# A change to a kernel

A Trainium2 kernel in raw Bass. Each change is traced through the code before it is run; then its result is given, and at the end why.

## The inputs

From the reference program:

~~~python
kernel_name = 'mk_perceiver_d2_seqx_r8_6b68b2'
~~~

The reference program's inputs, by name, type and shape:

~~~text
x: float32 [32, 64, 128]
ctx_768: float32 [32, 128, 96]
mask_BxS2_bf1: bool [32, 128]
L0_xattn_Wq: float32 [128, 1024]
L0_xattn_Wk: float32 [96, 1024]
L0_xattn_Wv: float32 [96, 1024]
L0_xattn_Wo: float32 [1024, 128]
L0_xattn_bo: float32 [128]
L0_attn_A_log: float32 [128, 16]
L0_attn_Dp: float32 [128]
L0_attn_W_xproj: float32 [128, 160]
L0_attn_b_xproj: float32 [160]
L0_attn_W_out: float32 [128, 128]
L0_attn_b_out: float32 [128]
L0_ffn_Wr: float32 [8, 128]
L0_ffn_A: float32 [8, 64, 128]
L0_ffn_Bw: float32 [8, 128, 64]
L1_xattn_Wq: float32 [128, 128]
L1_xattn_Wk: float32 [96, 128]
L1_xattn_Wv: float32 [96, 128]
L1_xattn_Wo: float32 [128, 128]
L1_attn_W: float32 [128, 384]
L1_ffn_q_node_w: float32 [15, 128]
L1_ffn_q_node_b: float32 [15]
L1_ffn_q_w1: float32 [16, 128, 64]
L1_ffn_q_b1: float32 [16, 64]
L1_ffn_q_w2: float32 [16, 64, 128]
L1_ffn_q_b2: float32 [16, 128]
L1_ffn_k_node_w: float32 [15, 128]
L1_ffn_k_node_b: float32 [15]
L1_ffn_k_w1: float32 [16, 128, 64]
L1_ffn_k_b1: float32 [16, 64]
L1_ffn_k_w2: float32 [16, 64, 128]
L1_ffn_k_b2: float32 [16, 128]
L1_ffn_v_node_w: float32 [15, 128]
L1_ffn_v_node_b: float32 [15]
L1_ffn_v_w1: float32 [16, 128, 64]
L1_ffn_v_b1: float32 [16, 64]
L1_ffn_v_w2: float32 [16, 64, 128]
L1_ffn_v_b2: float32 [16, 128]
~~~

## The kernel

This version passes the check below. Parts that the changes do not touch are left out, as marked.

~~~python
from contextlib import ExitStack
import numpy as np
import concourse.bass as bass
from concourse import mybir
F32 = mybir.dt.float32
BF16 = mybir.dt.bfloat16
U8 = mybir.dt.uint8
ALU = mybir.AluOpType
ACT = mybir.ActivationFunctionType
AX = mybir.AxisListType
P = 128
EPS = 1e-5
BIG = 1e30
MASK_NEG = -9000000000000000.0
STOP = 99
def wait(eng, sem, value):
    if isinstance(value, int) and value <= 0:
        return
    eng.wait_ge(sem, value)
def build(nc, A, out):
    B, S, D = 32, 64, 128
    KEYS, CD = 128, 96
    H = 16
    T = B * S // P
    CH = 4
    CT = T // CH
    CW = CT * P
    NS = 16
    E, R = 8, 64
    LV, LW = 16, 64
    NB = LV * LW // P
    NN = 15
    XA_SCALE = (64 ** -0.5, 8 ** -0.5)
    D_SCALE = float(D) ** -0.5
    def own_tiles(k):
        return CT if k == 0 else CT - 1
    def tiles_before(k, c, rest=False):
        return sum((CT - own_tiles(m) if rest else own_tiles(m)) * (CH if m < k else c) for m in range(k + 1))
    with ExitStack() as ctx:
        def sb(name, shape, dt=F32):
            return ctx.enter_context(nc.sbuf_tensor(name, shape, dt))
        def sem(name):
            return ctx.enter_context(nc.semaphore(name))
        bank = [ctx.enter_context(nc.psum_tensor(f"bank{n}", [P, 1024], F32)) for n in range(4)]
        def ps(n):
            return bank[n // 2][:, 512 * (n % 2):512 * (n % 2) + 512]
# ... lines 47 to 62 left out
        M = sb("M", [P, H, CD])
        N = sb("N", [CD, H, P])
        hmask = sb("hmask", [P, H])
        pool = sb("pool", [P, 17920])
        def at(o, shape, parts=P, dt=F32):
            n = int(np.prod(shape))
            words = n * (2 if dt is BF16 else 4) // 4
            v = pool[0:parts, o:o + words]
            if dt is not F32:
                v = v.bitcast(dt)
            if len(shape) == 2:
                v = v.rearrange("p (a b) -> p a b", b=shape[1])
            elif len(shape) == 3:
                v = v.rearrange("p (a b c) -> p a b c", b=shape[1], c=shape[2])
            return v
        qmT = [at(2048 * n, (2, H, S)) for n in range(2)]
        OT = [at(4096 + 2048 * n, (H, P), CD) for n in range(2)]
        prob = [at(8192 + 1024 * n, (8, KEYS)) for n in range(2)]
        PT = [at(10240 + 1024 * n, (8, P)) for n in range(2)]
# ... lines 82 to 96 left out
        wqT = at(8192, (H, P), 64)
        wkT = at(10240, (H, CD), 64)
        wvT = at(11776, (H, CD), 64)
        wo = at(13312, (H, P), 64)
        wx = sb("wx", [P, 160])
        wout = sb("wout", [P, P])
        bx = sb("bx", [P, 1])
        bbc = sb("bbc", [32, 1])
        alog = sb("alog", [P, NS])
        amin = sb("amin", [P, NS])
        dp = sb("dp", [P, 1])
        ddp = sb("ddp", [P, P])
        delta = at(0, (2048,))
        du = at(2048, (2048,))
        abar = [at(4096 + 2048 * n, (2048,)) for n in range(2)]
        bxs = [at(8192 + 512 * n, (512,)) for n in range(2)]
        hs = [at(9216 + 512 * n, (512,)) for n in range(2)]
        hc = [at(10240 + 512 * n, (512,)) for n in range(2)]
        tmp = [at(11264 + 512 * n, (512,)) for n in range(4)]
        yT = at(13312, (2048,))
        bcs = at(15360, (2048,), 96, BF16)
        bcf = at(16384, (512,), 32)
        bcr = at(16896, (512,), 32)
        bselb = sb("bselb", [96, 32, P], BF16)
        wrT = sb("wrT", [P, E])
        aT = at(0, (E * R // P, P))
        bw = at(512, (E * R // P, D))
        midT = [at(1024 + 2048 * n, (4, CW)) for n in range(2)]
        lg = sb("lg", [B, E])
        gt = sb("gt", [B, E, E])
        eq = sb("eq", [B, E, E])
        tri = sb("tri", [B, E, E])
        rank = sb("rank", [B, E])
        lmx = sb("lmx", [B, 2])
        gate = sb("gate", [B, E])
        gT = sb("gT", [E, B])
        esel = sb("esel", [E, 4, P])
        gx = sb("gx", [P, 4, B])
# ... lines 135 to 165 left out
        def S_(name):
            if name not in names:
                names[name] = sem(name)
            return names[name]
        phases = [0] * 5
        def end_phase(eng, k):
            phases[k] += 1
            eng.drain().then_inc(s_phase, 1)
            eng.wait_ge(s_phase, 5 * phases[k])
        def pt_bank(layer, hh):
            return ps(6 if layer and hh else 4)
# ... lines 177 to 203 left out
                def load(b, n):
                    if layer == 0:
                        src = A["ctx"][:, bass.ds(b, 1), :].rearrange("p a c -> p (a c)")
                        sp.dma_start(cx[:, n, :], src).then_inc(cx_in[n], 16)
                    else:
                        sp.dma_start(cxT[:, n, :], A["ctxT"][:, bass.ds(b * KEYS, KEYS)]).then_inc(cx_in[n], 16)
# ... lines 210 to 217 left out
            def stop():
                sp.wait_ge(ld["scan"], 112); sp.wait_ge(ld["tree"], 320); sp.wait_ge(ld["l1x"], 64); sp.wait_ge(ld["moe"], 16)
                sp.dma_start(out, x[:]).then_inc(s_out, 16)
                sp.wait_ge(s_out, 16)
# ... lines 222 to 240 left out
        def _(g):
# ... lines 242 to 279 left out
            def layernorm(k):
                g.wait_ge(S_("ln_r"), k + 1)
                for c in range(CH):
                    g.wait_ge(S_("ln_ev"), CH * k + c + 1)
                    for m in range(own_tiles(k), CT):
                        t = CT * c + m
                        g.tensor_scalar(xn[:, c % 2, m, :], x[:, t, :], mean[:, t:t + 1], rstd[:, t:t + 1],
                                        ALU.subtract, ALU.mult).then_inc(S_("ln_xng"), 1)
            def normalise(layer):
                recip, done = S_(f"xa_recip{layer}"), S_(f"xa_prob{layer}")
                g.sem_inc(done, 2)
                with g.Fori(0, T) as t:
                    for u in range(2):
                        g.wait_ge(recip, 2 * t + u + 1)
                        g.tensor_tensor(prob[u], prob[u], rs[:, u, :, None].broadcast_to([P, 8, KEYS]),
                                        ALU.mult).then_inc(done, 1)
            phases[1] += 1
            g.wait_ge(s_phase, 5)
            normalise(0)
            end_phase(g, 1)
            if STOP == 0: return
            layernorm(1)
            for n in range(NS):
                g.wait_ge(S_("sc_abar0"), n + 1)
                g.memset(abar[n % 2][:, 0:2048:S], 0.0).then_inc(S_("sc_abar"), 1)
            end_phase(g, 1)
            if STOP == 1: return
            layernorm(2)
            end_phase(g, 1)
            if STOP == 2: return
            layernorm(3)
            normalise(1)
            end_phase(g, 1)
            if STOP == 3: return
            layernorm(4)
            g.memset(pd, 0.0).then_inc(S_("pd_zero"), 1)
            g.memset(keep, 1.0).then_inc(S_("g3"), 1)
            g.wait_ge(S_("g3"), 1)
            for u in range(2):
                ku = keep[64 * u:64 * u + 64, :]
# ... lines 320 to 328 left out
        def _(pe):
            def norm_transposes(k):
                if k == 0:
                    pe.wait_ge(S_("consts"), 4)
                for c in range(CH):
                    pe.wait_ge(S_("ln_ev"), CH * k + c + 1)
                    for m in range(CT):
                        if m < own_tiles(k):
                            pe.wait_ge(S_("ln_xn"), tiles_before(k, c) + m + 1)
                        else:
                            pe.wait_ge(S_("ln_xng"), tiles_before(k, c, rest=True) + m - own_tiles(k) + 1)
                        tr = pe.transpose(ps(c % 2)[:, P * m:P * m + P], xn[:, c % 2, m, :], ident[:])
                    tr.then_inc(S_("ln_tr"), 1)
            def turns(layer, tb, u, hh):
                if tb is None:
                    return
                b = 2 * tb + u
                if hh == 0:
                    pe.wait_ge(S_(f"xa_prob{layer}"), b + 3)
                pe.wait_ge(S_(f"xa_ptev{layer}"), 2 * b + hh + 1)
                for j in range(4):
                    mm = pe.transpose(pt_bank(layer, hh)[:, P * j:P * j + P], prob[u][:, 4 * hh + j, :], ident[:])
                mm.then_inc(S_(f"xa_pt{layer}"), 1)
# ... lines 352 to 368 left out
                    def queries(c):
                        if tq is None:
                            return
                        wait(pe, q_out, 4 * tq + c)
                        for h in range(4):
                            mm = pe.matmul(ps(6)[0:CD, P * h:P * h + P], M[:, 4 * c + h, :],
                                           xnT[:, bass.ds(tq * P, P)], start=True, stop=True)
                        mm.then_inc(S_("xa_q0"), 1)
# ... lines 377 to 389 left out
                    def values(u, hh):
                        if tb is None:
                            return
                        b = 2 * tb + u
                        slot = 2 * (1 - f) + u
                        if hh == 0:
                            pe.wait_ge(cx_in[slot], 16 * group[0] + 16)
                        pe.wait_ge(S_("xa_ptev0"), 2 * b + hh + 2)
                        pe.wait_ge(S_("xa_oev0"), 2 * b + hh + 1)
                        pe.matmul(ps(5)[0:CD, :], cx[:, slot, :], PT[u][:, 4 * hh:4 * hh + 4, :],
                                  start=True, stop=True).then_inc(S_("xa_o0"), 1)
                    def project():
                        if tb is None:
                            return
                        pe.wait_ge(S_("xa_add0"), tb + 1)
                        pe.wait_ge(S_("xa_oev0"), 4 * tb + 4)
                        pe.matmul(ps(7)[:, 0:P], ones[:], rows[:, 0:P], start=True, stop=False)
                        for h in range(H):
                            if h == H // 2:
                                pe.wait_ge(S_("xa_oev0"), 4 * tb + 5)
                            mm = pe.matmul(ps(7)[:, 0:P], OT[1 - f][:, h, :], N[:, h, :], start=False, stop=(h == H - 1))
                        mm.then_inc(S_("xa_y0"), 1)
# ... lines 412 to 431 left out
            def xattn1():
                pe.wait_ge(ld["l1x"], 16 * 4)
                for c in range(8):
                    if c >= 2:
                        pe.wait_ge(S_("xa_kev"), c - 1)
                    pe.matmul(ps(6 + c % 2), wk1[:], ctxT[:, CW * c:CW * c + CW], start=True, stop=True).then_inc(S_("xa_k"), 1)
                pe.wait_ge(S_("xa_kev"), 8)
                pe.wait_ge(S_("xa_mask"), 1)
# ... lines 440 to 443 left out
                    def queries():
                        if tq is None:
                            return
                        wait(pe, S_("xa_add1"), tq - 1)
                        wait(pe, S_("xa_qev1"), tq)
                        pe.matmul(ps(7)[:, P:2 * P], wq1[:], xnT[:, bass.ds(tq * P, P)], start=True, stop=True).then_inc(S_("xa_q1"), 1)
# ... lines 450 to 463 left out
                    def project_values(u):
                        if tb is None:
                            return
                        slot = 2 * (1 - f) + u
                        pe.wait_ge(cx_in[slot], 16 * (B // 4) + 16 * group[0] + 16)
                        pe.wait_ge(S_("xa_oev1"), 2 * tb + u + 1)
                        pe.matmul(ps(5)[:, 0:P], cxT[:, slot, :], wv1[:], start=True, stop=True).then_inc(S_("xa_v1"), 1)
                    def values(u):
                        if tb is None:
                            return
                        b = 2 * tb + u
                        pe.wait_ge(S_("xa_vev1"), b + 1)
                        pe.wait_ge(S_("xa_ptev1"), 2 * b + 4)
                        for g in range(4):
                            mm = pe.matmul(ps(5)[32 * g:32 * g + 32, 0:4 * S], vs[:, u, 32 * g:32 * g + 32],
                                           PT[u][:, 2 * g:2 * g + 2, :], start=True, stop=True)
                        mm.then_inc(S_("xa_o1"), 1)
                    def project():
                        if tb is None:
                            return
                        pe.wait_ge(S_("xa_add1"), tb + 1)
                        pe.wait_ge(S_("xa_oev1"), 2 * tb + 3)
                        if tq is not None:
                            pe.wait_ge(S_("xa_qev1"), tq + 1)
                        for m in range(4):
                            mm = pe.matmul(ps(7)[:, 0:P], Om[1 - f][:, m, :], wo1[:], start=(m == 0), stop=(m == 3))
                        mm.then_inc(S_("xa_y1"), 1)
# ... lines 491 to 510 left out
            end_phase(pe, 2)
            if STOP == -1: return
            xattn0()
            end_phase(pe, 2)
            if STOP == 0: return
            norm_transposes(1)
            pe.wait_ge(ld["scan"], 16 * 7)
            pe.wait_ge(S_("ln_ev"), 2 * CH + 2)
            pe.wait_ge(S_("ddp"), 1)
            for c in range(CH):
                xc = xnT[:, CW * c:CW * c + CW]
                if c >= 2:
                    pe.wait_ge(S_("sc_d0"), c - 1)
                pe.matmul(ps(c % 2), wx[:, 0:D], xc, start=True, stop=True).then_inc(S_("sc_dp"), 1)
                if c >= 2:
                    pe.wait_ge(S_("sc_bcf"), c - 1)
                pe.matmul(ps(2 + c % 2)[0:32, :], wx[:, D:D + 32], xc, start=True, stop=True).then_inc(S_("sc_bc"), 1)
                pe.matmul(ps(4 + c), ddp[:], xc, start=True, stop=False)
            pe.wait_ge(S_("sc_split"), CH)
            pe.wait_ge(S_("g1"), 10)
            pe.wait_ge(S_("sc_delta"), CH)
            for k in range(4 * NS):
                n, c = divmod(k, 4)
                if k >= 2:
                    pe.wait_ge(S_("sc_bx"), k - 1)
                pe.matmul(ps(k % 2), bselb[:, n, :], bcs[:, CW * c:CW * c + CW], start=True, stop=True).then_inc(S_("sc_b"), 1)
                if k >= 2:
                    pe.wait_ge(S_("sc_hc"), k - 1)
                pe.matmul(ps(2 + k % 2), bselb[:, 16 + n, :], bcs[:, CW * c:CW * c + CW], start=True, stop=True).then_inc(S_("sc_c"), 1)
                if k >= 2:
                    pe.matmul(ps(4 + (k - 2) % 4), ident[:], hc[k % 2], start=False, stop=(k - 2) // 4 == NS - 1).then_inc(S_("sc_acc"), 1)
            for k in range(4 * NS, 4 * NS + 2):
                pe.wait_ge(S_("sc_hc"), k - 1)
                pe.matmul(ps(4 + (k - 2) % 4), ident[:], hc[k % 2], start=False, stop=True).then_inc(S_("sc_acc"), 1)
            for c in range(CH):
                pe.wait_ge(S_("sc_yT"), c + 1)
                for t in range(CT * c, CT * c + CT):
                    o = ps(c)[:, P * (t % CT):P * (t % CT) + P]
                    pe.matmul(o, ones[:], rows[:, P:2 * P], start=True, stop=False)
                    mm = pe.matmul(o, yT[:, P * t:P * t + P], wout[:], start=False, stop=True)
# ... lines 551 to 563 left out
            for c in range(CH):
                for k in range(4):
                    n = 4 * c + k
                    if n >= 2:
                        pe.wait_ge(S_("me_mev"), n - 1)
                    pe.matmul(ps(n % 2), aT[:, k, :], xnT[:, CW * c:CW * c + CW], start=True, stop=True).then_inc(S_("me_m"), 1)
                pe.wait_ge(S_("me_mev"), 4 * c + 4)
                for t in range(CT):
# ... lines 572 to 626 left out
            for c in range(CH):
                pe.matmul(ps(2 + c)[0:96, :], nw[:], xnT[:, CW * c:CW * c + CW], start=True, stop=True).then_inc(S_("tr_sc"), 1)
            for c in range(CH):
                pe.wait_ge(S_("tr_dec"), c + 1)
                pe.matmul(ps(2 + c)[0:96, :], pathb[:], decb[c % 2][:], start=True, stop=True).then_inc(S_("tr_z"), 1)
            pe.wait_ge(S_("tr_sel"), 2 * CH)
            def hidden(g2):
                c, w = divmod(g2, 3)
                r = slice(32 * w, 32 * w + LV)
                for k in range(NB):
                    n = NB * g2 + k
                    if n >= 4:
                        pe.wait_ge(S_("lf_h0" if n % 2 == 0 else "lf_h1"), (n - 4) // 2 + 1)
                    pe.matmul(ps(n % 4), lselb[r, k, :], seln[r, CW * c:CW * c + CW], start=True, stop=False)
                    pe.matmul(ps(n % 4), w1[:, w, P * k:P * k + P], xnT[:, CW * c:CW * c + CW], start=False,
                              stop=True).then_inc(S_("lf_pre"), 1)
# ... lines 643 to 675 left out
        def _(dve):
            def statistics(t):
                tile = bass.ds(t, 1)
                dve.bn_stats(st6[:, tile, :].rearrange("p a b -> p (a b)"),
                             x[:, tile, :].rearrange("p a b -> p (a b)")).then_inc(S_("ln_st"), 1)
            def add_chunk(c, y):
                xt = x[:, CT * c:CT * c + CT, :].rearrange("p a b -> p (a b)")
                dve.tensor_tensor(xt, y, xt, ALU.add).then_inc(S_("x_add"), 1)
                adds[0] += 1
                dve.wait_ge(S_("x_add"), adds[0])
                for t in range(CT * c, CT * c + CT):
                    statistics(t)
            adds = [0]
            def layernorm(k):
                me, ve, mo, vo = (st6[:, :, n] for n in (1, 2, 4, 5))
                dve.wait_ge(S_("ln_st"), T * (k + 1))
                dve.tensor_tensor(lnv[:, 0], me, mo, ALU.subtract).then_inc(S_("ln_a"), 1)
                dve.tensor_tensor(lnv[:, 1], ve, vo, ALU.add).then_inc(S_("ln_a"), 1)
                dve.tensor_tensor(lnv[:, 2], me, mo, ALU.add).then_inc(S_("ln_a"), 1)
                dve.wait_ge(S_("ln_a"), 5 * k + 3)
                dve.tensor_tensor(lnv[:, 0], lnv[:, 0], lnv[:, 0], ALU.mult).then_inc(S_("ln_a"), 1)
                dve.tensor_scalar(mean[:], lnv[:, 2], 0.5, None, ALU.mult).then_inc(S_("ln_a"), 1)
                dve.wait_ge(S_("ln_a"), 5 * k + 5)
                dve.scalar_tensor_tensor(out=lnv[:, 1], in0=lnv[:, 1], scalar=4.0 / D, in1=lnv[:, 0],
                                         op0=ALU.mult, op1=ALU.add).then_inc(S_("ln_mv"), 1)
                dve.wait_ge(S_("ln_std"), k + 1)
                dve.reciprocal(rstd[:], std[:]).then_inc(S_("ln_r"), 1)
                dve.wait_ge(S_("ln_r"), k + 1)
                for c in range(CH):
                    dve.wait_ge(S_("ln_ev"), CH * k + c + 1)
                    for m in range(own_tiles(k)):
                        t = CT * c + m
                        dve.tensor_scalar(xn[:, c % 2, m, :], x[:, t, :], mean[:, t:t + 1], rstd[:, t:t + 1],
                                          ALU.subtract, ALU.mult).then_inc(S_("ln_xn"), 1)
            def xattn(layer):
                n_q, n_o = ((4, 2), (1, 1))[layer]
                def sl(name):
                    return S_(f"xa_{name}{layer}")
                if layer == 0:
                    for c in range(4):
                        dve.wait_ge(S_("xa_m"), c + 1)
                        dve.tensor_scalar(M[:, 4 * c:4 * c + 4, :], ps(c)[:, 0:4 * CD].rearrange("p (a b) -> p a b", b=CD),
                                          XA_SCALE[0], None, ALU.mult).then_inc(S_("xa_w"), 1)
                        dve.wait_ge(S_("xa_n"), c + 1)
                        dve.tensor_copy(N[:, 4 * c:4 * c + 4, :],
                                        ps(4 + c)[0:CD, :].rearrange("p (a b) -> p a b", b=P)).then_inc(S_("xa_w"), 1)
                else:
                    dve.wait_ge(S_("hmask"), 1)
                    dve.tensor_reduce(gmask[:], hmask[:].rearrange("p (g m) -> p m g", m=4), AX.X, ALU.add).then_inc(S_("gmask"), 1)
                    dve.wait_ge(S_("gmask"), 1)
                    dve.tensor_scalar(hmask[:], hmask[:], XA_SCALE[1], None, ALU.mult).then_inc(S_("gmask"), 1)
                    dve.wait_ge(ld["msk"], 16)
                    dve.tensor_scalar(mrow, msk8, -1.0, BIG, ALU.add, ALU.mult).then_inc(S_("xa_mask"), 1)
                    for c in range(0, 8):
                        dve.wait_ge(S_("xa_k"), c + 1)
                        dve.tensor_copy(kTx[:, CW * c:CW * c + CW], ps(6 + c % 2)).then_inc(S_("xa_kev"), 1)
                    dve.wait_ge(S_("gmask"), 2)
                dve.sem_inc(sl("oev"), 1)
                dve.sem_inc(sl("add"), 1)
                def body(tq, ta, tb, f):
                    def queries(c):
                        if tq is None or c >= n_q:
                            return
                        dve.wait_ge(sl("q"), n_q * tq + c + 1)
                        wait(dve, sl("sc"), 2 * tq - 2)
                        if layer == 0:
                            dve.tensor_copy(qmT[1 - f][0:CD, :, 4 * c:4 * c + 4, :].rearrange("p u h t -> p h u t"),
                                            ps(6)[0:CD, :].rearrange("p (h u t) -> p h u t", u=2, t=S)).then_inc(sl("qev"), 1)
                        else:
                            q = ps(7)[:, P:2 * P].rearrange("p (u t) -> p u t", t=S)
                            dve.tensor_tensor(qmT[1 - f], q[:, :, None, :].broadcast_to([P, 2, H, S]),
                                              hmask[:, None, :, None].broadcast_to([P, 2, H, S]), ALU.mult).then_inc(sl("qev"), 1)
                    def maxima(u):
                        if ta is None:
                            return
                        dve.wait_ge(sl("sc"), 2 * ta + u + 1)
                        dve.tensor_reduce(nmx[:, u, :], bank[u][:, :].rearrange("p (j k) -> p j k", k=KEYS), AX.X, ALU.max,
                                          negate=True).then_inc(sl("mx"), 1)
                    def reciprocals(t, u):
                        if t is None:
                            return
                        dve.wait_ge(sl("exp"), 2 * t + u + 3)
                        dve.wait_ge(sl("prob"), 2 * t + u + 1)
                        dve.reciprocal(rs[:, u, :], sm[:, u, :]).then_inc(sl("recip"), 1)
                    def outputs(u, hh):
# ... lines 761 to 769 left out
                        else:
                            dve.tensor_tensor(Om[1 - f][:, :, 64 * u:64 * u + 64],
                                              ps(5)[:, 0:4 * S].rearrange("p (h t) -> p h t", t=S),
                                              gmask[:, :, None].broadcast_to([P, 4, S]), ALU.mult).then_inc(sl("oev"), 1)
                    def own_values(u):
                        if tb is None or layer == 0:
                            return
                        dve.wait_ge(sl("v"), 2 * tb + u + 1)
                        dve.wait_ge(sl("o"), 2 * tb + u + 1)
                        dve.tensor_copy(vs[:, u, :], ps(5)[:, 0:P]).then_inc(sl("vev"), 1)
                    def add():
                        if tb is None:
                            return
                        dve.wait_ge(sl("y"), tb + 3)
                        xt = x[:, bass.ds(tb, 1), :].rearrange("p a b -> p (a b)")
                        dve.tensor_tensor(xt, ps(7)[:, 0:P], xt, ALU.add).then_inc(sl("add"), 1)
                        dve.wait_ge(sl("add"), tb + 2)
                        statistics(tb)
                    if layer == 0:
# ... lines 789 to 795 left out
                    else:
# ... lines 797 to 804 left out
                        outputs(1, 0)
                    add()
                body(0, None, None, 1)
                body(1, 0, None, 0)
# ... lines 809 to 812 left out
                body(None, None, T - 1, 0)
            for c in range(CH):
                dve.wait_ge(ld[f"x{c}"], 16)
                for t in range(CT * c, CT * c + CT):
                    statistics(t)
            layernorm(0)
            end_phase(dve, 3)
            if STOP == -1: return
            xattn(0)
            end_phase(dve, 3)
            if STOP == 0: return
            layernorm(1)
            dve.wait_ge(ld["scan"], 16 * 7)
            dve.tensor_scalar(ddp[:], ident[:], dp[:, 0:1], None, ALU.mult).then_inc(S_("ddp"), 1)
            dve.wait_ge(S_("ln_ev"), 2 * CH + 2)
            for c in range(CH):
                cc = slice(CW * c, CW * c + CW)
                dve.wait_ge(S_("sc_t"), c + 1)
                dve.tensor_scalar(delta[:, cc], ps(c % 2), bx[:, 0:1], 0.0, ALU.add, ALU.max).then_inc(S_("sc_d0"), 1)
                dve.wait_ge(S_("sc_bc"), c + 1)
                if c:
                    dve.wait_ge(S_("sc_sp"), 5 * c)
                dve.tensor_scalar(bcf, ps(2 + c % 2)[0:32, :], bbc[:, 0:1], None, ALU.add).then_inc(S_("sc_bcf"), 1)
                dve.wait_ge(S_("sc_bcf"), c + 1)
                dve.tensor_copy(bcs[0:32, cc], bcf).then_inc(S_("sc_sp"), 1)
                dve.wait_ge(S_("sc_sp"), 5 * c + 1)
                dve.tensor_tensor(bcr, bcf, bcs[0:32, cc], ALU.subtract).then_inc(S_("sc_sp"), 1)
                dve.wait_ge(S_("sc_sp"), 5 * c + 2)
                dve.tensor_copy(bcs[32:64, cc], bcr).then_inc(S_("sc_sp"), 1)
                dve.wait_ge(S_("sc_sp"), 5 * c + 3)
                dve.tensor_copy(bcf, bcs[32:64, cc]).then_inc(S_("sc_sp"), 1)
                dve.wait_ge(S_("sc_sp"), 5 * c + 4)
                dve.tensor_tensor(bcf, bcr, bcf, ALU.subtract).then_inc(S_("sc_sp"), 1)
                dve.wait_ge(S_("sc_sp"), 5 * c + 5)
                dve.tensor_copy(bcs[64:96, cc], bcf).then_inc(S_("sc_split"), 1)
                dve.wait_ge(S_("sc_split"), c + 1)
            for c in range(CH):
                cc = slice(CW * c, CW * c + CW)
                dve.wait_ge(S_("sc_ln"), c + 1)
                dve.wait_ge(S_("sc_d0"), c + 1)
                dve.tensor_tensor(delta[:, cc], delta[:, cc], tmp[c], ALU.add).then_inc(S_("sc_delta"), 1)
                dve.wait_ge(S_("sc_delta"), c + 1)
                dve.tensor_tensor(du[:, cc], delta[:, cc], xnT[:, cc], ALU.mult).then_inc(S_("sc_du"), 1)
            for k in range(4 * NS + 1):
                n, c = divmod(k, 4)
                if k < 4 * NS:
                    cc = slice(CW * c, CW * c + CW)
                    dve.wait_ge(S_("sc_b"), k + 1)
                    if k == 0:
                        dve.wait_ge(S_("sc_du"), CH)
                    dve.tensor_tensor(bxs[k % 2], ps(k % 2), du[:, cc], ALU.mult).then_inc(S_("sc_bx"), 1)
                if k:
                    m = k - 1
                    dve.wait_ge(S_("sc_c"), m + 1)
                    dve.wait_ge(S_("sc_h"), m + 1)
                    if m >= 2:
                        dve.wait_ge(S_("sc_acc"), m - 1)
                    dve.tensor_tensor(hc[m % 2], ps(2 + m % 2), hs[m % 2], ALU.mult).then_inc(S_("sc_hc"), 1)
                if k < 4 * NS:
                    dve.wait_ge(S_("sc_bx"), k + 1)
                    dve.wait_ge(S_("sc_abar"), n + 1)
                    if k >= 2:
                        dve.wait_ge(S_("sc_hc"), k - 1)
                    dve.tensor_tensor_scan(hs[k % 2], abar[n % 2][:, cc], bxs[k % 2], 0.0, ALU.mult, ALU.add).then_inc(S_("sc_h"), 1)
            for c in range(CH):
                dve.wait_ge(S_("sc_out"), c + 1)
                add_chunk(c, ps(c))
            end_phase(dve, 3)
            if STOP == 1: return
            layernorm(2)
            link = [0]
            def chain(ins):
                ins.then_inc(S_("chain"), 1)
                link[0] += 1
                dve.wait_ge(S_("chain"), link[0])
            dve.wait_ge(S_("me_lg"), 1)
            chain(dve.tensor_copy(lg[:], ps(7)[0:B, 0:E]))
            li = lg[:, :, None].broadcast_to([B, E, E])
            lj = lg[:, None, :].broadcast_to([B, E, E])
            chain(dve.tensor_tensor(eq[:], lj, li, ALU.is_equal))
            dve.wait_ge(S_("g1"), 7)
            chain(dve.tensor_tensor(eq[:], eq[:], tri[:], ALU.mult))
            chain(dve.tensor_tensor(gt[:], lj, li, ALU.is_gt))
            chain(dve.tensor_tensor(gt[:], gt[:], eq[:], ALU.add))
            chain(dve.tensor_reduce(rank[:], gt[:], AX.X, ALU.add))
            chain(dve.tensor_scalar(rank[:], rank[:], 1.5, None, ALU.is_lt))
            chain(dve.tensor_reduce(lmx[:, 0:1], lg[:], AX.X, ALU.max))
            chain(dve.tensor_scalar(lg[:], lg[:], lmx[:, 0:1], None, ALU.subtract))
            dve.sem_inc(S_("me_lsub"), 1)
            dve.wait_ge(S_("me_exp"), 1)
            chain(dve.tensor_tensor(gate[:], gate[:], rank[:], ALU.mult))
            chain(dve.tensor_reduce(lmx[:, 1:2], gate[:], AX.X, ALU.add))
            chain(dve.reciprocal(lmx[:, 1:2], lmx[:, 1:2]))
            dve.tensor_scalar(gate[:], gate[:], lmx[:, 1:2], None, ALU.mult).then_inc(S_("me_gate"), 1)
            dve.wait_ge(S_("me_gT"), 1)
            dve.tensor_copy(gT[:], ps(7)[0:E, 64:64 + B]).then_inc(S_("me_gTs"), 1)
            dve.wait_ge(S_("me_gx"), 1)
            chain(dve.tensor_copy(gx[:], ps(7)[:, 128:128 + 4 * B].rearrange("p (k b) -> p k b", b=B)))
            for c in range(CH):
                for k in range(4):
# ... lines 913 to 916 left out
                    dve.tensor_tensor(midT[c % 2][:, k, :].rearrange("p (b s) -> p b s", s=S),
                                      ps(n % 2).rearrange("p (b s) -> p b s", s=S),
                                      gx[:, k, 8 * c:8 * c + 8, None].broadcast_to([P, 8, S]), ALU.mult).then_inc(S_("me_mev"), 1)
            for c in range(CH):
                dve.wait_ge(S_("me_y"), c + 1)
# ... lines 922 to 928 left out
            def attend(k):
                def chunk(c):
                    return slice(8 * c, 8 * c + 8)
# ... lines 932 to 946 left out
                for u in range(2):
                    r = slice(64 * u, 64 * u + 64)
                    dve.tensor_tensor(pd[r, :, 64 * u:64 * u + 64], sc[r], ars[r, :, None].broadcast_to([64, T, S]),
                                      ALU.mult).then_inc(S_("at_p"), 1)
                for c in range(CH):
                    dve.wait_ge(S_("at_y"), CH * k + c + 1)
                    if k == 0:
                        add_chunk(c, ps(6 + c % 2))
                    else:
                        xt = x[:, CT * c:CT * c + CT, :].rearrange("p a b -> p (a b)")
                        dve.tensor_tensor(xt, ps(6 + c % 2), xt, ALU.add).then_inc(S_("x_add"), 1)
            layernorm(4)
            for c in range(CH):
# ... lines 960 to 967 left out
            for c in range(CH + 1):
# ... lines 969 to 974 left out
                if c:
                    cc = slice(CW * (c - 1), CW * c)
                    dve.wait_ge(S_("tr_z"), c)
                    dve.tensor_scalar(selT[:, cc], ps(1 + c)[0:96, :], rights[:, 0:1], None, ALU.is_equal).then_inc(S_("tr_sel"), 1)
                    dve.tensor_scalar(seln[:, cc], ps(1 + c)[0:96, :], rights[:, 0:1], -BIG, ALU.not_equal,
                                      ALU.mult).then_inc(S_("tr_sel"), 1)
            for g2 in range(3 * CH + 1):
                if g2 < 3 * CH:
# ... lines 983 to 989 left out
                if g2:
# ... lines 991 to 994 left out
                    if w < 2:
                        dve.tensor_copy((qT, kT)[w][:, cc], o).then_inc(S_("lf_oev"), 1)
                    else:
                        dve.tensor_copy(v[:, CT * c:CT * c + CT, :], o.rearrange("p (a b) -> p a b", b=D)).then_inc(S_("lf_oev"), 1)
# ... lines 999 to 1005 left out
        def _(act):
            def layernorm(k):
                if k == 0:
                    act.wait_ge(S_("consts"), 4)
                    act.sem_inc(S_("ln_ev"), 2)
                act.activation(warm[:, k:k + 1], epsc[:, 0:1], ACT.Sqrt)
                act.wait_ge(S_("ln_mv"), k + 1)
                act.activation(std[:], lnv[:, 1], ACT.Sqrt, bias=epsc[:, 0:1], scale=0.25).then_inc(S_("ln_std"), 1)
                if k < 5:
                    act.activation(warm[:, 8 + k:9 + k], epsc[:, 0:1], ACT.Exp)
                for c in range(CH):
                    act.wait_ge(S_("ln_tr"), CH * k + c + 1)
                    act.copy(xnT[:, c * CW:c * CW + CW], ps(c % 2)).then_inc(S_("ln_ev"), 1)
            def xattn(layer):
                def sl(name):
                    return S_(f"xa_{name}{layer}")
                act.sem_inc(sl("ptev"), 1 + layer)
                act.sem_inc(sl("exp"), 2)
                def body(ta, tb):
                    def exponentials(u):
                        if ta is None:
                            return
                        b = 2 * ta + u
                        act.wait_ge(sl("mx"), b + 1)
                        wait(act, sl("pt"), 2 * b - 2)
                        for j in range(8):
                            ex = act.activation(prob[u][:, j, :], bank[u][:, P * j:P * j + P], ACT.Exp,
                                                bias=nmx[:, u, j:j + 1], accum_out=sm[:, u, j:j + 1])
                        ex.then_inc(sl("exp"), 1)
                    def turned(u, hh):
                        if tb is None:
                            return
                        b = 2 * tb + u
                        act.wait_ge(sl("pt"), 2 * b + hh + 1)
                        act.wait_ge(sl("o"), (2 * b + hh + 1) if layer == 0 else b + 1)
                        act.copy(PT[u][:, 4 * hh:4 * hh + 4, :],
                                 pt_bank(layer, hh).rearrange("p (j r) -> p j r", r=P)).then_inc(sl("ptev"), 1)
                    turned(0, 0)
# ... lines 1044 to 1053 left out
                body(None, T - 1)
            layernorm(0)
            end_phase(act, 4)
            if STOP == -1: return
            xattn(0)
            end_phase(act, 4)
            if STOP == 0: return
            layernorm(1)
            act.wait_ge(ld["scan"], 16 * 7)
            act.activation(amin[:], alog[:], ACT.Exp).then_inc(S_("sc_a"), 1)
            act.wait_ge(S_("sc_a"), 1)
            act.mul(amin[:], amin[:], -1.0).then_inc(S_("sc_a"), 1)
            for c in range(CH):
                act.wait_ge(S_("sc_dp"), c + 1)
                act.activation(tmp[c], ps(c % 2), ACT.Abs, bias=bx[:, 0:1]).then_inc(S_("sc_t"), 1)
            for c in range(CH):
                act.wait_ge(S_("sc_t"), CH)
                act.activation(tmp[c], tmp[c], ACT.Exp, scale=-1.0).then_inc(S_("sc_e"), 1)
            for c in range(CH):
                act.wait_ge(S_("sc_e"), c + 1)
                act.activation(tmp[c], tmp[c], ACT.Ln, bias=onec[:, 0:1]).then_inc(S_("sc_ln"), 1)
            act.wait_ge(S_("sc_delta"), CH)
            act.wait_ge(S_("sc_a"), 2)
            for n in range(NS):
                if n >= 2:
                    act.wait_ge(S_("sc_h"), 4 * (n - 1))
                act.activation(abar[n % 2], delta, ACT.Exp, scale=amin[:, n:n + 1]).then_inc(S_("sc_abar0"), 1)
            for c in range(CH):
                act.wait_ge(S_("sc_acc"), 4 * (NS - 1) + c + 1)
                act.copy(yT[:, CW * c:CW * c + CW], ps(4 + c)).then_inc(S_("sc_yT"), 1)
            end_phase(act, 4)
            if STOP == 1: return
            layernorm(2)
            act.wait_ge(S_("me_lsub"), 1)
            act.activation(gate[:], lg[:], ACT.Exp).then_inc(S_("me_exp"), 1)
            end_phase(act, 4)
            if STOP == 2: return
            layernorm(3)
            xattn(1)
            end_phase(act, 4)
            if STOP == 3: return
            def attend(k):
                act.wait_ge(S_("at_sub"), k + 1)
                act.activation(sc, sc, ACT.Exp).then_inc(S_("at_exp"), 1)
                for c in range(CH):
                    act.wait_ge(S_("at_pt"), CH * k + c + 1)
                    act.copy(pdT[:, CT * c:CT * c + CT, :], ps(2 + c).rearrange("p (a b) -> p a b", b=P)).then_inc(S_("at_ptev"), 1)
            layernorm(4)
            for n in range(2 * CH):
                c, w = divmod(n, 2)
                act.wait_ge(S_("sa_q"), n + 1)
                act.copy((qT, kT)[w][:, CW * c:CW * c + CW], ps(n % 2)).then_inc(S_("sa_qk"), 1)
            attend(0)
            end_phase(act, 4)
            if STOP == 4: return
            layernorm(5)
            for c in range(CH):
                for w in range(3):
                    g2 = 3 * c + w
                    for k in range(0, NB, 2):
                        n = NB * g2 + k
                        act.wait_ge(S_("lf_pre"), n + 1)
                        if g2 >= 2:
                            act.wait_ge(S_("lf_o"), g2 - 1)
                        act.activation(hT[g2 % 2][:, k, :], ps(n % 4), ACT.Relu, bias=b1[:, w, k:k + 1]).then_inc(S_("lf_h0"), 1)
            end_phase(act, 4)
            if STOP == 5: return
# ... lines 1121 to 1136 left out
def kernel(**inputs):
    import concourse.bacc as bacc
    from concourse.bass_utils import run_bass_kernel_spmd as run
    def a(name):
        return np.asarray(inputs[name])
    T, B, D = 16, 32, 128
# ... lines 1143 to 1147 left out
    def blocks(m, rows=128):
        return m.reshape(-1, rows, m.shape[-1]).transpose(1, 0, 2)
# ... lines 1150 to 1180 left out
    for name, m in w.items():
        arrays["in_" + name] = m = np.ascontiguousarray(m)
        aps[name] = nc.dram_tensor("in_" + name, m.shape, mybir.dt.from_np(m.dtype), kind="ExternalInput").ap()
    out = nc.dram_tensor("out_0", (128, T, D), F32, kind="ExternalOutput").ap()
# ... lines 1185 to 1188 left out
~~~

## The check

Each version is built for the chip and then run in the instruction-level simulator with its race detector on. The run must end, and the outputs must be finite and agree with the reference within bounds. A version can fail by a data race, a semaphore race, a deadlock, NaN or inf, wrong values, a read of memory that it has not written, or a refusal by the build. The simulator fills memory that was never written with NaN and refuses most reads of bytes that still belong to an earlier tile. The race detector takes semaphore waits and drains, with what follows from them, as order. Queue order serves between TensorE's matmuls and transposes, except in the row-tile case below; on another engine it does not order a compute instruction's write after an earlier compute instruction's read, whatever the distance. It also counts as data races, when nothing orders them, two engines on one PSUM bank and 32-partition quadrant, reads included; two matmuls from different row tiles of one tiling mode into one bank and quadrant; and two Pool instructions in which different Q7 cores both read or both write the same 16 partitions, the cores being counted from each operand's start partition. A wait on an engine's compute instruction covers its earlier compute instructions. Most reads of SBUF or PSUM bytes last written under another tensor's name are refused, padding included.

## Change 1, to the kernel above

~~~diff
--- before.py
+++ after.py
@@ -109,14 +109,15 @@
         delta = at(0, (2048,))
         du = at(2048, (2048,))
         abar = [at(4096 + 2048 * n, (2048,)) for n in range(2)]
-        bxs = [at(8192 + 512 * n, (512,)) for n in range(2)]
         hs = [at(9216 + 512 * n, (512,)) for n in range(2)]
         hc = [at(10240 + 512 * n, (512,)) for n in range(2)]
         tmp = [at(11264 + 512 * n, (512,)) for n in range(4)]
+        bn = [at(o, (512,)) for o in (11264, 11776)]
+        bxs = [at(o, (512,)) for o in (8192, 8704, 12288, 12800)]
         yT = at(13312, (2048,))
         bcs = at(15360, (2048,), 96, BF16)
-        bcf = at(16384, (512,), 32)
-        bcr = at(16896, (512,), 32)
+        bcr = [at(16384 + 512 * n, (512,), 32) for n in range(2)]
+        bcm = [at(17408 + 256 * n, (512,), 32, BF16) for n in range(2)]
         bselb = sb("bselb", [96, 32, P], BF16)
         wrT = sb("wrT", [P, E])
         aT = at(0, (E * R // P, P))
@@ -299,9 +300,27 @@
             end_phase(g, 1)
             if STOP == 0: return
             layernorm(1)
-            for n in range(NS):
-                g.wait_ge(S_("sc_abar0"), n + 1)
-                g.memset(abar[n % 2][:, 0:2048:S], 0.0).then_inc(S_("sc_abar"), 1)
+            for c in range(CH):
+                g.wait_ge(S_("sc_r1"), c + 1)
+                if c >= 2:
+                    g.wait_ge(S_("sc_lo"), c - 1)
+                g.tensor_copy(bcm[c % 2], bcr[c % 2]).then_inc(S_("sc_mid"), 1)
+                g.tensor_copy(bcs[32:64, CW * c:CW * c + CW], bcr[c % 2]).then_inc(S_("sc_mid"), 1)
+            def restart(k):
+                n, c = divmod(k, CH)
+                g.wait_ge(S_("sc_abar0"), k + 1)
+                g.memset(abar[n % 2][:, CW * c:CW * c + CW:S], 0.0).then_inc(S_("sc_abar"), 1)
+            g.wait_ge(S_("sc_du"), CH)
+            for c in range(CH):
+                restart(c)
+            for k in range(CH * NS):
+                c = k % CH
+                g.wait_ge(S_("sc_bn"), k + 1)
+                if k >= 4:
+                    g.wait_ge(S_("sc_h"), k - 3)
+                g.tensor_tensor(bxs[k % 4], bn[k % 2], du[:, CW * c:CW * c + CW], ALU.mult).then_inc(S_("sc_bx"), 1)
+                if k + CH < CH * NS:
+                    restart(k + CH)
             end_phase(g, 1)
             if STOP == 1: return
             layernorm(2)
@@ -523,16 +542,18 @@
                     pe.wait_ge(S_("sc_d0"), c - 1)
                 pe.matmul(ps(c % 2), wx[:, 0:D], xc, start=True, stop=True).then_inc(S_("sc_dp"), 1)
                 if c >= 2:
-                    pe.wait_ge(S_("sc_bcf"), c - 1)
+                    pe.wait_ge(S_("sc_r1"), c - 1)
                 pe.matmul(ps(2 + c % 2)[0:32, :], wx[:, D:D + 32], xc, start=True, stop=True).then_inc(S_("sc_bc"), 1)
                 pe.matmul(ps(4 + c), ddp[:], xc, start=True, stop=False)
-            pe.wait_ge(S_("sc_split"), CH)
+            pe.wait_ge(S_("sc_hi"), CH)
+            pe.wait_ge(S_("sc_mid"), 2 * CH)
+            pe.wait_ge(S_("sc_lo"), CH)
             pe.wait_ge(S_("g1"), 10)
             pe.wait_ge(S_("sc_delta"), CH)
             for k in range(4 * NS):
                 n, c = divmod(k, 4)
                 if k >= 2:
-                    pe.wait_ge(S_("sc_bx"), k - 1)
+                    pe.wait_ge(S_("sc_bn"), k - 1)
                 pe.matmul(ps(k % 2), bselb[:, n, :], bcs[:, CW * c:CW * c + CW], start=True, stop=True).then_inc(S_("sc_b"), 1)
                 if k >= 2:
                     pe.wait_ge(S_("sc_hc"), k - 1)
@@ -825,27 +846,22 @@
             dve.wait_ge(ld["scan"], 16 * 7)
             dve.tensor_scalar(ddp[:], ident[:], dp[:, 0:1], None, ALU.mult).then_inc(S_("ddp"), 1)
             dve.wait_ge(S_("ln_ev"), 2 * CH + 2)
+            def third(c):
+                dve.wait_ge(S_("sc_mid"), 2 * (c + 1))
+                dve.wait_ge(S_("sc_r1"), c + 1)
+                dve.tensor_tensor(bcs[64:96, CW * c:CW * c + CW], bcr[c % 2], bcm[c % 2], ALU.subtract).then_inc(S_("sc_lo"), 1)
             for c in range(CH):
                 cc = slice(CW * c, CW * c + CW)
                 dve.wait_ge(S_("sc_t"), c + 1)
                 dve.tensor_scalar(delta[:, cc], ps(c % 2), bx[:, 0:1], 0.0, ALU.add, ALU.max).then_inc(S_("sc_d0"), 1)
-                dve.wait_ge(S_("sc_bc"), c + 1)
+                dve.wait_ge(S_("sc_hi"), c + 1)
+                if c >= 2:
+                    dve.wait_ge(S_("sc_mid"), 2 * (c - 1))
+                dve.scalar_tensor_tensor(out=bcr[c % 2], in0=ps(2 + c % 2)[0:32, :], scalar=bbc[:, 0:1],
+                                         in1=bcs[0:32, cc], op0=ALU.add, op1=ALU.subtract).then_inc(S_("sc_r1"), 1)
                 if c:
-                    dve.wait_ge(S_("sc_sp"), 5 * c)
-                dve.tensor_scalar(bcf, ps(2 + c % 2)[0:32, :], bbc[:, 0:1], None, ALU.add).then_inc(S_("sc_bcf"), 1)
-                dve.wait_ge(S_("sc_bcf"), c + 1)
-                dve.tensor_copy(bcs[0:32, cc], bcf).then_inc(S_("sc_sp"), 1)
-                dve.wait_ge(S_("sc_sp"), 5 * c + 1)
-                dve.tensor_tensor(bcr, bcf, bcs[0:32, cc], ALU.subtract).then_inc(S_("sc_sp"), 1)
-                dve.wait_ge(S_("sc_sp"), 5 * c + 2)
-                dve.tensor_copy(bcs[32:64, cc], bcr).then_inc(S_("sc_sp"), 1)
-                dve.wait_ge(S_("sc_sp"), 5 * c + 3)
-                dve.tensor_copy(bcf, bcs[32:64, cc]).then_inc(S_("sc_sp"), 1)
-                dve.wait_ge(S_("sc_sp"), 5 * c + 4)
-                dve.tensor_tensor(bcf, bcr, bcf, ALU.subtract).then_inc(S_("sc_sp"), 1)
-                dve.wait_ge(S_("sc_sp"), 5 * c + 5)
-                dve.tensor_copy(bcs[64:96, cc], bcf).then_inc(S_("sc_split"), 1)
-                dve.wait_ge(S_("sc_split"), c + 1)
+                    third(c - 1)
+            third(CH - 1)
             for c in range(CH):
                 cc = slice(CW * c, CW * c + CW)
                 dve.wait_ge(S_("sc_ln"), c + 1)
@@ -853,14 +869,15 @@
                 dve.tensor_tensor(delta[:, cc], delta[:, cc], tmp[c], ALU.add).then_inc(S_("sc_delta"), 1)
                 dve.wait_ge(S_("sc_delta"), c + 1)
                 dve.tensor_tensor(du[:, cc], delta[:, cc], xnT[:, cc], ALU.mult).then_inc(S_("sc_du"), 1)
-            for k in range(4 * NS + 1):
-                n, c = divmod(k, 4)
-                if k < 4 * NS:
-                    cc = slice(CW * c, CW * c + CW)
-                    dve.wait_ge(S_("sc_b"), k + 1)
-                    if k == 0:
-                        dve.wait_ge(S_("sc_du"), CH)
-                    dve.tensor_tensor(bxs[k % 2], ps(k % 2), du[:, cc], ALU.mult).then_inc(S_("sc_bx"), 1)
+            for k in range(CH * NS + 1):
+                n, c = divmod(k, CH)
+                if k < CH * NS:
+                    dve.wait_ge(S_("sc_bx"), k + 1)
+                    dve.wait_ge(S_("sc_abar"), k + 1)
+                    if k >= 2:
+                        dve.wait_ge(S_("sc_hc"), k - 1)
+                    dve.tensor_tensor_scan(hs[k % 2], abar[n % 2][:, CW * c:CW * c + CW], bxs[k % 4], 0.0, ALU.mult,
+                                           ALU.add).then_inc(S_("sc_h"), 1)
                 if k:
                     m = k - 1
                     dve.wait_ge(S_("sc_c"), m + 1)
@@ -868,12 +885,6 @@
                     if m >= 2:
                         dve.wait_ge(S_("sc_acc"), m - 1)
                     dve.tensor_tensor(hc[m % 2], ps(2 + m % 2), hs[m % 2], ALU.mult).then_inc(S_("sc_hc"), 1)
-                if k < 4 * NS:
-                    dve.wait_ge(S_("sc_bx"), k + 1)
-                    dve.wait_ge(S_("sc_abar"), n + 1)
-                    if k >= 2:
-                        dve.wait_ge(S_("sc_hc"), k - 1)
-                    dve.tensor_tensor_scan(hs[k % 2], abar[n % 2][:, cc], bxs[k % 2], 0.0, ALU.mult, ALU.add).then_inc(S_("sc_h"), 1)
             for c in range(CH):
                 dve.wait_ge(S_("sc_out"), c + 1)
                 add_chunk(c, ps(c))
@@ -1066,18 +1077,32 @@
             for c in range(CH):
                 act.wait_ge(S_("sc_dp"), c + 1)
                 act.activation(tmp[c], ps(c % 2), ACT.Abs, bias=bx[:, 0:1]).then_inc(S_("sc_t"), 1)
+                act.wait_ge(S_("sc_bc"), c + 1)
+                act.activation(bcs[0:32, CW * c:CW * c + CW], ps(2 + c % 2)[0:32, :], ACT.Identity,
+                               bias=bbc[:, 0:1]).then_inc(S_("sc_hi"), 1)
             for c in range(CH):
                 act.wait_ge(S_("sc_t"), CH)
                 act.activation(tmp[c], tmp[c], ACT.Exp, scale=-1.0).then_inc(S_("sc_e"), 1)
             for c in range(CH):
                 act.wait_ge(S_("sc_e"), c + 1)
                 act.activation(tmp[c], tmp[c], ACT.Ln, bias=onec[:, 0:1]).then_inc(S_("sc_ln"), 1)
-            act.wait_ge(S_("sc_delta"), CH)
+            def decay(k):
+                n, c = divmod(k, CH)
+                cc = slice(CW * c, CW * c + CW)
+                if k >= 2 * CH:
+                    act.wait_ge(S_("sc_h"), k - 2 * CH + 1)
+                act.activation(abar[n % 2][:, cc], delta[:, cc], ACT.Exp, scale=amin[:, n:n + 1]).then_inc(S_("sc_abar0"), 1)
             act.wait_ge(S_("sc_a"), 2)
-            for n in range(NS):
-                if n >= 2:
-                    act.wait_ge(S_("sc_h"), 4 * (n - 1))
-                act.activation(abar[n % 2], delta, ACT.Exp, scale=amin[:, n:n + 1]).then_inc(S_("sc_abar0"), 1)
+            for c in range(CH):
+                act.wait_ge(S_("sc_delta"), c + 1)
+                decay(c)
+            for k in range(CH * NS):
+                act.wait_ge(S_("sc_b"), k + 1)
+                if k >= 2:
+                    act.wait_ge(S_("sc_bx"), k - 1)
+                act.copy(bn[k % 2], ps(k % 2)).then_inc(S_("sc_bn"), 1)
+                if k + CH < CH * NS:
+                    decay(k + CH)
             for c in range(CH):
                 act.wait_ge(S_("sc_acc"), 4 * (NS - 1) + c + 1)
                 act.copy(yT[:, CW * c:CW * c + CW], ps(4 + c)).then_inc(S_("sc_yT"), 1)
~~~

### Trace

1. Hunks in order.
 - Layout: `bn` at pool words 11264 and 11776; `bxs` becomes four slots at 8192, 8704, 12288, 12800; `bcf` goes; `bcr` doubles at 16384 and 16896; `bcm` bf16 at 17408 and 17664.
 - Pool: makes the middle bf16 part (`sc_mid`), restarts `abar` per chunk, and multiplies `bxs = bn * du` (`sc_bx`).
 - PE: waits on `sc_r1`, then on `sc_hi`, `sc_mid`, `sc_lo`; the main loop waits on `sc_bn`.
 - DVE: the split becomes `scalar_tensor_tensor` into `bcr[c % 2]` plus `third(c)`; the scan moves ahead of the `hc` product.
 - ACT: writes `bcs[0:32]`, computes decay per chunk, and copies `ps(k % 2)` into `bn`.

2. Space. `bcs` has 2048 bf16 = 1024 words, 15360 to 16384. `bcr` ends at 17408. `bcm` takes 256 words each and ends at 17920, exactly the pool width. `bn` covers `tmp[0]` and `tmp[1]`; `bxs[2]` and `bxs[3]` cover `tmp[2]` and `tmp[3]`. All are views of the one tensor `pool`, so names do not clash.

3. Can `bn` or `bxs` overwrite a live `tmp`? The ACT copy waits `sc_b >= 1`; that PE matmul follows `pe.wait_ge(S_("sc_delta"), CH)`, which comes after every read of `tmp[c]`. Pool's `bxs` writes wait `sc_bn`, behind the same chain. Closed.

4. Operand legality. Pool touches only SBUF (`bcr`, `bcm`, `bcs`, `bn`, `du`, `bxs`, `abar`). The `scalar_tensor_tensor` has one PSUM tensor (`ps(2 + c % 2)[0:32]`) and one SBUF tensor (`bcs[0:32]`), within the one-PSUM-input limit in the Trainium skill's PSUM page. `third` reads two SBUF inputs, both starting at partition 0. ACT's Identity reads PSUM and writes bf16 to SBUF, which is allowed.

5. PSUM banks in the projection. ACT reads `ps(2 + c % 2)` after `sc_bc`, DVE reads it after `sc_hi`, and PE rewrites it at c=2 after `sc_r1 >= 1`, which follows both. For `ps(c % 2)`: `sc_dp`, then `sc_t`, then `sc_d0`, then PE. Ordered. The main loop's first writes to ps(0) to ps(3) come after `sc_delta >= 4` and `sc_lo >= 4`. Ordered.

6. Pool cores. The copy into `bcs[32:64]` has cores 0 and 1 writing partitions 32 to 63, where a full-height instruction uses cores 2 and 3. Earlier neighbours are the layernorm `xn` writes: Pool's `sc_r1 >= 1` follows DVE, ACT, and PE, which waited `ln_xng`. Later neighbour is `restart(0)`: `g.wait_ge(S_("sc_du"), CH)` follows `third(3)`, which waited `sc_mid >= 8`. Both sides are ordered.

7. `bcm` reuse. At c=2 Pool writes `bcm[0]` after `sc_lo >= 1`, that is, after `third(0)` has read it. At c=3 it waits 2. Closed.

8. `bcr` reuse. Readers of `bcr[0]` holding chunk 0 are Pool's two copies and DVE's `third(0)`. DVE's order is:
 - c=0: d0(0), r1(0).
 - c=1: d0(1), r1(1), third(0).
 - c=2: wait `sc_t >= 3`, d0(2), wait `sc_hi >= 3`, wait `sc_mid >= 2`, r1(2) writing `bcr[0]`, third(1).
 The wait `sc_mid >= 2` covers Pool's two copies of chunk 0. Does anything cover `third(0)`, a DVE read of `bcr[0]`?

9. Each wait before r1(2), followed back:
 - `sc_t >= 3`: ACT Abs(2), after PE dp(2), which waited `sc_d0 >= 1`. That is d0(0), earlier than third(0).
 - `sc_hi >= 3`: ACT Identity(2), after `sc_bc >= 3`; that PE matmul waited `sc_r1 >= 1`, that is r1(0), earlier than third(0).
 - `sc_mid >= 2`: Pool's chunk-0 copies, which waited only `sc_r1 >= 1`.
 - `sc_lo` is waited only by Pool, at c=2 after `sc_r1 >= 3`, and by PE after its projection loop. Both are too late.
 None of these proves any DVE instruction at or beyond third(0) complete.

10. Is DVE queue order enough? The check says that on an engine other than TensorE it does not order a write after an earlier read, whatever the distance. The intervening d0(2) carries an increment, but DVE does not wait on it before r1(2). The removed block had `dve.wait_ge(S_("sc_sp"), ...)` and `dve.wait_ge(S_("sc_split"), c + 1)`, which closed such reuse of `bcf` and `bcr`. The new code has no counterpart on `sc_lo`. At c=3 the same holds: r1(3) writes `bcr[1]`, read by third(1) at the end of iteration 2, with waits `sc_mid >= 4`, `sc_hi >= 4` and `sc_t >= 4`, which reach back only to d0(1) and r1(1). This stays an unordered write after read.

11. Main loop, k=0, 1, a middle k, 63. ACT writes `bn[k % 2]` after `sc_bx >= k - 1`, so product k-2 is done. Pool writes `bxs[k % 4]` after `sc_h >= k - 3`, so scan k-4 is done. DVE's scan writes `hs[k % 2]` after `sc_hc >= k - 1`. `hc[m % 2]` waits `sc_acc >= m - 1`. PE rewrites `ps(k % 2)` after `sc_bn >= k - 1` and `ps(2 + k % 2)` after `sc_hc >= k - 1`. Closed.

12. `abar`. `decay(k)` waits `sc_h >= k - 7`, so scan k-8 has read that chunk, and that scan had waited its memset. The memset waits `sc_abar0 >= k + 1`, and the scan waits `sc_abar >= k + 1`. The memset touches columns 0, 64, ... of its 512-column chunk, the sequence starts. Values agree.

13. Deadlock? At k=20, `decay(24)` needs `sc_h >= 17`, scan 16, whose product 16 came from `bn(16)`, already issued. Pool's `restart(24)` needs decay 24 only. `bn(21)` needs `sc_bx >= 20`, product 19. No cycle. At k=63 no decay follows, and the last counts are 64 on both sides. Each of these semaphores has one incrementing engine.

14. Weighing. Values, space, legality and progress all close. The one open item is DVE's r1(2) overwriting `bcr[0]` after `third(0)` read it, and again r1(3) on `bcr[1]`, with no semaphore path on any schedule. It comes early in the scan phase. Timing would probably keep the values right, but the detector goes by order. The forecast is a data race.

Verdict before the run: it fails with a data race (chance of passing: 6 in 100).

### Result

The version failed with a data race.

~~~text
RaceCondition: Single-core race (core 0)
WRITE(pool) without proper synchronization with prior op READ(pool) which is DVE instruction #296, but this WRITE is only synchronized with DVE instructions through #293.
Prior Instruction I-3617 : DVE TensorTensor wait:S[sc_r1]>=1 out=[dt.bfloat16@pool_set+2324480:[[35840, 32], [1, 512]]] in=[dt.float32@pool_set+16384:[[17920, 32], [1, 512]], dt.bfloat16@pool_set+34816:[[35840, 32], [1, 512]]] op=AluOpType.subtract  update:S[sc_lo]++1
Current Instruction I-3622 : DVE TensorScalarPtr wait:S[sc_mid]>=2 out=[dt.float32@pool_set+16384:[[17920, 32], [1, 512]]] in=[dt.float32@bank1_set:[[1024, 32], [1, 512]], dt.float32@bbc_set:[[1, 32], [1, 1]], dt.bfloat16@pool_set+31744:[[35840, 32], [1, 512]]] op0=AluOpType.add reverse0=False op1=AluOpType.subtract reverse1=False apply_transpose=False is_tensor_scalar_addr=False is_scalar_tensor_tensor=True is_tensor_tensor_scan=False negate_second_output=False  update:S[sc_r1]++1
~~~

## Trying a fix

Steps 8 to 10 found this. I-3617, DVE #296, is `third(0)` reading `bcr[0]` at pool+16384; I-3622 is the `scalar_tensor_tensor` of c=2 writing it, synchronized only through #293. Its wait `sc_mid>=2` omits `third`. DVE needs `sc_lo >= c - 1` there; this also covers `bcr[1]`.

~~~diff
--- before.py
+++ after.py
@@ -858,4 +858,5 @@
                 if c >= 2:
                     dve.wait_ge(S_("sc_mid"), 2 * (c - 1))
+                    dve.wait_ge(S_("sc_lo"), c - 1)
                 dve.scalar_tensor_tensor(out=bcr[c % 2], in0=ps(2 + c % 2)[0:32, :], scalar=bbc[:, 0:1],
                                          in1=bcs[0:32, cc], op0=ALU.add, op1=ALU.subtract).then_inc(S_("sc_r1"), 1)
~~~

At c=2 the new wait asks for one `sc_lo`, which `third(0)` gave in iteration 1; at c=3 it asks for two, and `third(1)` precedes it. Both are queued before the wait, so no cycle arises, and later increments follow it on DVE. No space or total changes. The main risk is a second race in the reordered scan or the Pool copies that the first error hid, though a recount of their waits finds none. Chance of passing: 90 in 100.

The patched version passed the check.

The run confirms that the `sc_lo` wait closes the race on `bcr[0]` and that no second fault was hidden; the patched version was not run on a chip. It cures the fault by completion order. It gives up only DVE's freedom to start the `sc_r1` instruction before `third(c - 2)` has finished, and keeps every part of the change.

## Why change 1 failed

The deciding rule comes from the check's text: queue order on an engine other than TensorE does not order a write after an earlier read, whatever the distance. Before the change, DVE's own waits on `sc_sp` and `sc_split` after each step of the split protected the reuse of `bcf` and `bcr`.

On a chip the values would likely survive (not run). The Trainium skill's tensor-engine page makes VectorE strict FIFO, and `delta`'s `tensor_scalar` stands between the two instructions. The vector-engine page measures stale data only for a read after a write, and one intervening DVE op removes it.

The trace in hindsight. Steps 8 to 10 decided it, and they hold: they name the pair, follow the three waits back, and apply the check's rule for queue order. The c=3 case on `bcr[1]` has the same shape, though the message does not report it; the patched version closes it with `sc_lo` >= 2. Its passing run also bears out, for the check, the steps on the main loop, `abar`, the Pool cores and deadlock. The increments of `g1`, on which PE waits before the main loop, are in left-out lines; for them only the passing run speaks.

To carry over. When a rewrite replaces a chain of self-waits with alternating buffers, follow the waits before each rewrite of a buffer back to all its readers, including, outside TensorE, a reader on the writing engine itself; a wait on another engine covers that reader only where its path leads back to the reader's completion.
